# A change to a kernel

A Trainium2 kernel in raw Bass. Each change is traced through the code before it is run; then its result is given, and at the end why.

## The inputs

From the reference program:

~~~python
kernel_name = 'mk_recurrent_d1_jaxref_r8_89405d'
_drawn_inputs = setup_inputs
def setup_inputs(seed: int=0):
    np.random.seed(seed)
    _w = jnp.asarray
    def _L0_attn_setup():
        import jax, jax.numpy as jnp
        import numpy as np
        D = 128
        H = 16
        DH = D // H
        key = jax.random.key(seed)
        ks = jax.random.split(key, 7)
        s = 0.02
        return {'z': jax.random.normal(ks[0], (8, 128, D), dtype=jnp.float32), 'ln_w': jnp.ones((D,), dtype=jnp.float32), 'ln_b': jnp.zeros((D,), dtype=jnp.float32), 'W_qkv': jax.random.normal(ks[1], (D, 3 * D), dtype=jnp.float32) * s, 'b_qkv': jnp.zeros((3 * D,), dtype=jnp.float32), 'W_proj': jax.random.normal(ks[2], (D, D), dtype=jnp.float32) * s, 'b_proj': jnp.zeros((D,), dtype=jnp.float32)}
    _L0_attn_in = _L0_attn_setup()
    def _L0_ffn_setup():
        import jax, jax.numpy as jnp
        import numpy as np
        from jax import lax
        D = 128
        H = 512
        E = 8
        TOPK = 2
        key = jax.random.key(seed)
        ks = jax.random.split(key, 7)
        s = 0.02
        return {'x': jax.random.normal(ks[0], (2, 256, D), dtype=jnp.float32), 'W1': jax.random.normal(ks[1], (E, D, H), dtype=jnp.float32) * s, 'b1': jnp.zeros((E, H), dtype=jnp.float32), 'W2': jax.random.normal(ks[2], (E, H, D), dtype=jnp.float32) * s, 'b2': jnp.zeros((E, D), dtype=jnp.float32), 'Wr': jax.random.normal(ks[3], (D, E), dtype=jnp.float32) * s, 'br': jnp.zeros((E,), dtype=jnp.float32)}
    _L0_ffn_in = _L0_ffn_setup()
    _d = {'L0_attn_z': _L0_attn_in['z'], 'L0_attn_ln_w': _L0_attn_in['ln_w'], 'L0_attn_ln_b': _L0_attn_in['ln_b'], 'L0_attn_W_qkv': _L0_attn_in['W_qkv'], 'L0_attn_b_qkv': _L0_attn_in['b_qkv'], 'L0_attn_W_proj': _L0_attn_in['W_proj'], 'L0_attn_b_proj': _L0_attn_in['b_proj'], 'L0_ffn_W1': _L0_ffn_in['W1'], 'L0_ffn_b1': _L0_ffn_in['b1'], 'L0_ffn_W2': _L0_ffn_in['W2'], 'L0_ffn_b2': _L0_ffn_in['b2'], 'L0_ffn_Wr': _L0_ffn_in['Wr'], 'L0_ffn_br': _L0_ffn_in['br']}
    _x0 = _d['L0_attn_z']
    _d['L0_attn_z'] = jax.random.normal(jax.random.fold_in(jax.random.key(seed), 1), (4, 1024, 128), dtype=_x0.dtype)
    del _x0
    return _d
def setup_inputs(seed=0):
    import zlib
    import numpy as np
    out = dict(_drawn_inputs(seed))
    spreads = {'L0_attn_ln_w': (1.0, 0.6),
     'L0_attn_ln_b': (0.0, 0.8),
     'L0_attn_b_qkv': (0.0, 0.8),
     'L0_attn_b_proj': (0.0, 0.8),
     'L0_ffn_b1': (0.0, 0.8),
     'L0_ffn_b2': (0.0, 0.1),
     'L0_ffn_br': (0.0, 0.1)}
    factors = {'L0_attn_W_qkv': 8.0, 'L0_attn_W_proj': 8.0, 'L0_ffn_W1': 2.961, 'L0_ffn_W2': 2.671}
    for name, (base, spread) in spreads.items():
        noise = np.random.default_rng([zlib.crc32(name.encode()), seed]).standard_normal(out[name].shape)
        drawn = base * np.exp(spread * noise) if base else spread * noise
        out[name] = jnp.asarray(drawn.astype(out[name].dtype))
    for name, factor in factors.items():
        out[name] = (out[name] * factor).astype(out[name].dtype)
    return out
~~~

## The kernel

This version passes the check below. Parts that the changes do not touch are left out, as marked.

~~~python
from contextlib import ExitStack
import concourse.bass as bass
from concourse import mybir
ALU = mybir.AluOpType
ACT = mybir.ActivationFunctionType
AX = mybir.AxisListType
F32 = mybir.dt.float32
F32R = mybir.dt.float32r
BF16 = mybir.dt.bfloat16
I32 = mybir.dt.int32
P = 128
TG = 512
TT = TG // P
PARTS = 3
QROWS = 96
SROWS = QROWS + PARTS
VC = 32
# ... lines 18 to 32 left out
def run_slots(slots, *plans):
    for s in slots:
        for plan, shift in plans:
            for step in plan.get(s + shift, []):
                step()
def attention_and_experts(nc, x, ln_w, ln_b, w_qkv, b_qkv, w_proj, b_proj, w1, b1, w2, b2, w_r, b_r, out):
    B, N, D = x.shape
    E, _, HID = w1.shape
    H = 16
    DH = D // H
    SCALE = float(DH) ** -0.5
    NG = B * N // TG
    HC = HID // P
    HT = E * HC
    KT = N // P
    NT = N // P
    NHEAD = B * H
    HB = 4
    RAW = 8
    NIT = NHEAD // HB
    LAG = 6
    assert D == P and N % TG == 0 and N // TG == 2 and HID % P == 0
    x_g = x.rearrange("b (g t p) d -> (b g) p t d", p=P, t=TT)
    out_g = out.rearrange("b (g t p) d -> (b g) p t d", p=P, t=TT)
    q_dram = nc.dram_tensor("q_parts_dram", (B, D, PARTS, N), BF16, kind="Internal").ap()
    k_dram = nc.dram_tensor("k_parts_dram", (PARTS, B, D, PARTS, N), BF16, kind="Internal").ap()
    w_dram = nc.dram_tensor("expert_w_dram", (NG, TT, E, P), F32, kind="Internal").ap()
    m_dram = nc.dram_tensor("neg_max_dram", (HB, PARTS * NT, P), BF16, kind="Internal").ap()
    q_rows = q_dram.rearrange("b r i t -> (b r i) t")
    k_rows = k_dram.rearrange("j b r i t -> j (b r i) t")
    with ExitStack() as ctx:
# ... lines 64 to 67 left out
        xh = sb("xn_t_hi", [P, NG, TG], F32R)
        xl = sb("xn_t_lo", [P, NG, TG], F32R)
        ffn = sb("ffn_t", [P, NG, TG])
        v_sb = sb("v_sb", [P, B * KT, D])
        q_st = sb("q_stack", [P, HB, N], BF16)
        k_st = sb("k_stack", [P, HB, N], BF16)
        ident = sb("ident", [P, P])
        ident_b = sb("ident_b", [P, P], BF16)
        cols = sb("cols", [P, 64])
        zero8 = sb("zero8", [P, NT])
        mx = sb("neg_max", [P, HB, NT])
        nm = sb("neg_max_rest", [P, HB, NT])
        nmp = sb("neg_max_parts", [P, HB, PARTS, NT], BF16)
# ... lines 81 to 86 left out
        wbc = fs("expert_w_bc", [P, E, TG])
        hh = fs("h_hi", [P, 4, TG], F32R)
        hl = fs("h_lo", [P, 4, TG], F32R)
        h32 = fs("h_full", [P, 2, TG])
        prod = fs("prod", [P, 2, TG])
        acc = fs("acc", [P, TG])
        xz = fs("xz", [P, TT, D])
        xnT = fs("xn_t", [P, TG])
        znT = fs("zn_t", [P, TG])
        qkf = fs("qk_full", [P, 2, TG])
        qkp = fs("qk_parts", [P, 2, PARTS, TG], BF16)
# ... lines 98 to 103 left out
        nwt = fs("newton", [P, 4, TT])
        guess = fs("guess", [P, TT], I32)
        lg = fs("logits", [P, TT, E])
        top = fs("top8", [P, TT, 8])
        rt = fs("router", [P, 6, TT, E])
        rs = fs("router_sum", [P, 2, TT])
        wT = fs("w_t", [TT * E, P])
        rows = acc[0:48, 0:P]
        nmT = wT[0:PARTS * NT, :].bitcast(BF16).rearrange("k (s p) -> k s p", s=2)
# ... lines 113 to 116 left out
        p_sb = ats("p_ring", [P, 4, N])
        v_st = ats("v_stack", [P, HB, KT, VC])
        wp_sb = ats("wp_sb", [P, D])
        o_sb = ats("o_sb", [P, 2, TG])
        o9 = ats("o_sum", [P, 2, NT, DH + 1])
        rden = ats("rden", [P, 2, NT])
        msa = ats("msa", [P, B * NT, D])
        msaT = ats("msa_t", [P, 2, TG])
        y1 = ats("y1", [P, 2, TG])
        y2 = ats("y2", [P, 2, TG])
        x_out = ats("x_out", [P, 2, TT, D])
        att_ctx.close()
        psum = ctx.enter_context(nc.psum_tensor("psum", [P, 8 * TG], F32))
# ... lines 130 to 136 stand in the diff
        def col(i):
            return cols[:, i:i + 1]
        s = {}
        def S(name):
            if name not in s:
# ... lines 142 to 148 stand in the diff
            S(name)
        s_wbc = [sem(f"s_wbc{e}") for e in range(E)]
        def wait(eng, name, it, per, k):
            if isinstance(it, int):
                if it * per + k > 0:
                    eng.wait_ge(S(name), it * per + k)
            else:
                eng.wait_ge(S(name), it * per + k)
# ... lines 157 to 162 left out
        def G(t, g):
            return t[:, g, :] if isinstance(g, int) else t[:, bass.ds(g, 1), :].rearrange("p a t -> p (a t)")
        block = ctx.enter_context(nc.Block())
        def expert_phase(eng, experts, pre, first=None, extra=None):
            full = range(HT)
            def body(g, carry=True):
                plans = [(pre(g + 1), 0), (experts(g), 0)]
                if isinstance(g, int) and g == 0:
                    plans.insert(0, (first or {}, 0))
                if carry:
                    plans.insert(0, (experts(g - 1), HT))
                run_slots(full, *plans)
            body(0, carry=False)
            with eng.Fori(1, NG - 1) as g:
                body(g)
            last = NG - 1
            run_slots(full, (experts(last - 1), HT), (extra or {}, 0), (experts(last), 0))
            run_slots(range(LAG), (extra or {}, HT), (experts(last), HT))
        QP_ST = 6 * 16
# ... lines 182 to 191 left out
        def sp_load_x(sp, g):
            def step():
                wait(sp, "t2", g, 1, 0)
                src = x_g[g] if isinstance(g, int) else x_g[bass.ds(g, 1)].rearrange("a p t d -> (a p) t d")
                sp.dma_start(xz[:, :, :], src).then_inc(S("x"), 16)
            return step
        def sp_pre(sp, g):
            b, half = (g // 2, g % 2)
            def store_w():
                wait(sp, "wT", g, 1, 1)
                dst = w_dram[g] if isinstance(g, int) else w_dram[bass.ds(g, 1)].rearrange("a t e p -> (a t) e p")
                sp.dma_start(dst.rearrange("t e p -> (t e) p"), wT[:, :]).then_inc(S("w_st"), 16)
            def cut(t, bb):
                return t[bb] if isinstance(bb, int) else t[bass.ds(bb, 1)].rearrange("a r i t -> (a r) i t")
            def store_q():
                wait(sp, "qp", g, 2, 1)
                sp.dma_start(cut(q_dram, b)[:, :, tok(half)], qkp[:, 0, :, :]).then_inc(S("qp_st"), 16)
            def store_k():
                wait(sp, "qp", g, 2, 2)
                for j in range(PARTS):
                    dst = cut(k_dram[j], b)[:, :, tok(half)]
                    sp.dma_start(dst[:, 0:PARTS - j, :], qkp[:, 1, j:PARTS, :]).then_inc(S("qp_st"), 16)
                    if j:
                        sp.dma_start(dst[:, PARTS - j:PARTS, :], qkp[:, 1, 0:j, :]).then_inc(S("qp_st"), 16)
            def tok(hf):
                return slice(hf * TG, (hf + 1) * TG) if isinstance(hf, int) else bass.ds(hf * TG, TG)
            return [store_w], [store_q, store_k]
        def sp_wbc(sp, g, e):
            def step():
                if e == 0:
                    wait(sp, "w_st", g, 16, 16)
                wait(sp, "stt", g, E, e + 1 - E)
                src = w_dram[g, :, e, :] if isinstance(g, int) else \
                    w_dram[bass.ds(g, 1), :, e, :].rearrange("a t p -> (a t) p")
                sp.dma_start(wbc[:, e, :].rearrange("p (t c) -> p t c", t=TT), src.partition_broadcast(P))\
                    .then_inc(s_wbc[e], 16)
            return step
        def sp_stage(sp, n, u):
            r0 = n * (DH * PARTS)
            def rows_of(t):
                return t[r0:r0 + DH * PARTS, :] if isinstance(n, int) else t[bass.ds(r0, DH * PARTS), :]
            for j in range(PARTS):
                lo = j * DH * PARTS
                sp.dma_start(q_st[lo:lo + DH * PARTS, u, :], rows_of(q_rows)).then_inc(S(f"st{u}"), 16)
                sp.dma_start(k_st[lo:lo + DH * PARTS, u, :], rows_of(k_rows[j])).then_inc(S(f"st{u}"), 16)
        def sp_att(sp, it, last):
            for u in range(HB):
                m = u + 1
                if not (last and m >= HB):
                    slot, mit = m % HB, it + m // HB
                    wait(sp, "mTc", mit, HB, slot + 1)
                    sp.dma_start(m_dram[slot], nmT[:, slot % 2, :]).then_inc(S("m_st"), 16)
                    wait(sp, "m_st", mit, HB * 16, (slot + 1) * 16)
                    sp.dma_start(q_st[QROWS:SROWS, slot, :],
                                 m_dram[slot].rearrange("(i t) c -> i (t c)", i=PARTS)).then_inc(S(f"m_ld{slot}"), 16)
                if not last:
                    wait(sp, "S", it, HB * 2 * KT, (u + 1) * 2 * KT)
                    sp_stage(sp, (it + 1) * HB + u, u)
        @block.sync
        def _(sp):
            sp_load_x(sp, 0)()
            for r0, r1, src in ((0, HT, b1.rearrange("e (c p) -> (e c) p", p=P)), (HT, HT + E, b2),
# ... lines 254 to 257 left out
                sp.dma_start(rows[r0:r1, :], src).then_inc(S("rows"), 16)
# ... lines 259 to 277 left out
            def body(g):
# ... lines 279 to 282 left out
                if not (isinstance(g, int) and g == NG - 1):
# ... lines 284 to 286 left out
            with sp.Fori(1, NG - 1) as g:
                body(g)
            sp.wait_ge(S("zeros"), 4)
            sp.wait_ge(S("qp_st"), (NG - 1) * QP_ST)
            for u in range(HB):
                sp_stage(sp, u, u)
            body(NG - 1)
            sp.wait_ge(S("qp_st"), NG * QP_ST)
            sp.wait_ge(S("mTc"), 1)
            sp.dma_start(m_dram[0], nmT[:, 0, :]).then_inc(S("m_st"), 16)
            sp.wait_ge(S("m_st"), 16)
            sp.dma_start(q_st[QROWS:SROWS, 0, :], m_dram[0].rearrange("(i t) c -> i (t c)", i=PARTS))\
                .then_inc(S("m_ld0"), 16)
            sp.wait_ge(S("m2"), NG * HT)
            sp.dma_start(wp_sb[:, :], w_proj).then_inc(S("wp"), 16)
            sp_att(sp, 0, False)
            with sp.Fori(1, NIT - 1) as it:
                sp_att(sp, it, False)
            sp_att(sp, NIT - 1, True)
            for g in range(NG):
# ... lines 307 to 312 left out
            for g in (NG - 2, NG - 1):
                wait(sp, "ty", 0, 0, g + 1)
                sp.dma_start(out_g[g], x_out[:, g % 2, :, :]).then_inc(S(f"out{g % 2}"), 16)
            for k in (0, 1):
                sp.wait_ge(S(f"out{k}"), 16 * (NG // 2))
            sp.wait_ge(S("qp_st"), NG * QP_ST)
            sp.wait_ge(S("w_st"), NG * 16)
            sp.wait_ge(S("m_st"), NHEAD * 16)
        @block.gpsimd
        def _(pool):
            for n, t in enumerate((ident, ident_b)):
                pool.memset(t[:, :], 0.0).then_inc(S("pool"), 1)
                pool.wait_ge(S("pool"), n + 1)
                pool.affine_select(out=t[:, :], in_=t[:, :], compare_op=ALU.not_equal, fill=1.0, base=0,
                                   pattern=[[-1, P]], channel_multiplier=1).then_inc(S("ident"), 1)
            ch = Chain(pool, S("apool"))
# ... lines 329 to 335 stand in the diff
                def third(w):
                    def step():
                        wait(pool, "p1", g, 2, w + 1)
# ... lines 339 to 345 stand in the diff
                a, r = mx[:, u, :], nm[:, u, :]
                p = [nmp[:, u, i, :] for i in range(PARTS)]
                ch.mark(pool.tensor_tensor(p[0], a, zero8[:, :], ALU.add))
                ch.sync()
                ch.mark(pool.tensor_tensor(r, a, p[0], ALU.subtract))
# ... lines 351 to 354 left out
            def newton(g, k):
                def step():
                    y, hv, a = (nwt[:, i, :] for i in (1, 2, 3))
                    wait(pool, "guess", g, 2, k)
                    for n in range(NEWTON):
                        ch.mark(pool.tensor_tensor(a, y, y, ALU.mult))
                        ch.sync()
                        ch.mark(pool.tensor_tensor(a, a, hv, ALU.mult))
                        ch.sync()
                        ch.mark(pool.tensor_scalar(a, a, 1.5, None, ALU.add))
                        if n < NEWTON - 1:
                            ch.sync()
                            ch.mark(pool.tensor_tensor(y, y, a, ALU.mult))
                            ch.sync()
                    ch.end()
                    pool.tensor_tensor(y, y, a, ALU.mult).then_inc(S("nwt"), 1)
                return step
            def experts(g):
                def add(e):
                    def step():
                        wait(pool, "stt", g, E, e + 1)
                        if e > 1:
                            wait(pool, "acc", g, E - 1, e - 1)
                        pool.tensor_tensor(acc[:, :], acc[:, :], prod[:, e % 2, :], ALU.add).then_inc(S("acc"), 1)
                    return step
                return {4 * e + 7: [add(e)] for e in range(1, E - 1)}
            run_slots(range(HT), (pre(0), 0))
            expert_phase(pool, experts, pre,
                         first={n - 3: [lambda n=n: weights_lo(pool, n)] for n in range(RAW, 2 * E)},
                         extra={17: [lambda: neg_parts(0, 0)], HT + 1: [lambda: neg_parts(0, 1)]})
            pool.wait_ge(S("m2"), NG * HT)
            pool.memset(v_st[:, :, :, DH + 1:VC], 0.0).then_inc(S("vinit"), 1)
            pool.memset(v_st[:, :, :, DH:DH + 1], 1.0).then_inc(S("vinit"), 1)
            def stage_v(it, u):
                b, h = it // (H // HB), (it % (H // HB)) * HB + u
                wait(pool, "PV", it, HB * KT // 2, (u + 1 - HB) * KT // 2)
                if isinstance(b, int):
                    src = v_sb[:, b * KT:(b + 1) * KT, h * DH:(h + 1) * DH]
                else:
                    src = v_sb[:, bass.ds(b * KT, KT), bass.ds(h * DH, DH)]
                pool.tensor_copy(v_st[:, u, :, 0:DH], src).then_inc(S("vst"), 1)
            def att(it, first, last):
                for u in range(HB):
                    if not (first and u == 0):
# ... lines 399 to 402 left out
                    elif not last:
                        neg_parts(it + 1, m - HB)
            pool.wait_ge(S("vd"), NG)
            stage_v(0, 0)
            att(0, True, False)
            with pool.Fori(1, NIT - 1) as it:
                att(it, False, False)
            att(NIT - 1, False, True)
        @block.scalar
        def _(act):
            act.wait_ge(S("cols_t"), 1)
            act.activation(cols[:, 0:NROW], b7[:, 0:NROW], ACT.Copy).then_inc(S("cols"), 1)
# ... lines 415 to 419 left out
            def pre(g):
                def x_t():
                    wait(act, "t1", g, 1, 1)
                    wait(act, "xl", g, 1, 0)
                    wait(act, "lg", g, 1, 0)
                    act.activation(xnT[:, :], b5[:, :], ACT.Copy).then_inc(S("xnT"), 1)
                def z_t():
                    if isinstance(g, int) and g == 0:
                        act.wait_ge(S("cols"), 1)
                    wait(act, "t2", g, 1, 1)
                    wait(act, "v", g, 1, 0)
                    act.activation(znT[:, :], b6[:, :], ACT.Identity, scale=col(C_LNW), bias=col(C_LNB))\
                        .then_inc(S("znT"), 1)
# ... lines 433 to 441 stand in the diff
                def tanh():
                    wait(act, "dlt", g, 1, 1)
                    act.activation(rt[:, 1, :, :], rt[:, 0, :, :], ACT.Tanh, scale=0.5).then_inc(S("th"), 1)
                def w_t():
# ... lines 446 to 452 stand in the diff
                        wait(act, "h", g, HT, i + 1)
                        wait(act, "m2", g, HT, i - 3)
                        e, c = i // HC, i % HC
                        act.activation(hh[:, i % 4, :], bank[i % 2][:, :], ACT.Gelu, bias=col(C_B1 + i))\
                            .then_inc(S("hh"), 1)
                        wait(act, "hl", g, HT, i - 1)
                        act.activation(h32[:, i % 2, :], bank[i % 2][:, :], ACT.Gelu, bias=col(C_B1 + i))\
# ... lines 460 to 466 stand in the diff
            def hi(ns):
# ... lines 468 to 474 stand in the diff
                act.activation(o_sb[:, u % 2, :], b6[:, :], ACT.Copy).then_inc(S("oe"), 1)
            def att(it, first, last):
                for u in range(HB):
                    for i in range(2 * KT):
                        kt, a = i // 2, i % 2
# ... lines 480 to 486 stand in the diff
                                o_copy(it, u - 1)
                            elif not first:
                                o_copy(it - 1, HB - 1)
                        if i == 5:
                            if u + 1 < HB:
                                neg_max_t(it, u + 1)
                            elif not last:
                                neg_max_t(it + 1, 0)
            att(0, True, False)
            with act.Fori(1, NIT - 1) as it:
                att(it, False, False)
            att(NIT - 1, False, True)
            o_copy(NIT - 1, HB - 1)
            for g in range(NG):
# ... lines 501 to 504 left out
                act.activation(msaT[:, k, :], bank[k][:, :], ACT.Copy).then_inc(S("tmc"), 1)
        @block.tensor
        def _(pe):
            pe.wait_ge(S("ident"), 2)
            pe.wait_ge(S("rows"), 6 * 16)
            pe.transpose(b7[:, 0:NROW], rows[0:NROW, :], ident[0:NROW, 0:NROW]).then_inc(S("cols_t"), 1)
            pe.wait_ge(S("const"), 4 * 16)
            def pre(g):
                def t1():
                    wait(pe, "xn", g, 1, 1)
                    wait(pe, "qf", g, 1, 0)
                    for t in range(TT):
                        m = pe.transpose(b5[:, t * P:(t + 1) * P], xz[:, t, :], ident[:, :])
                    m.then_inc(S("t1"), 1)
                def t2():
                    wait(pe, "zn", g, 1, 1)
                    wait(pe, "kf", g, 1, 0)
                    for t in range(TT):
                        m = pe.transpose(b6[:, t * P:(t + 1) * P], xz[:, t, :], ident[:, :])
                    m.then_inc(S("t2"), 1)
                def logits():
                    wait(pe, "xnT", g, 1, 1)
                    if isinstance(g, int) and g == 0:
                        pe.wait_ge(S("cols"), 1)
                    wait(pe, "vd", g, 1, 0)
                    for t in range(TT):
                        m = pe.matmul(b7[:, t * E:(t + 1) * E], xnT[:, t * P:(t + 1) * P], wr_sb[:, :],
                                      start=True, stop=True)
                    m.then_inc(S("lg"), 1)
                def qk():
                    wait(pe, "znT", g, 1, 1)
                    pe.matmul(b5[:, :], wqkv_sb[:, 0:D], znT[:, :], start=True, stop=True).then_inc(S("q"), 1)
                    pe.matmul(b6[:, :], wqkv_sb[:, D:2 * D], znT[:, :], start=True, stop=True).then_inc(S("k"), 1)
                def w_t():
                    wait(pe, "w", g, 1, 1)
                    pe.transpose(b7[0:TT * E, 0:P], rt[:, 5, :, :].rearrange("p t e -> p (t e)"), ident[:, :])\
                        .then_inc(S("wt"), 1)
                def v():
                    wait(pe, "wT", g, 1, 1)
                    for t in range(TT):
# ... lines 545 to 551 stand in the diff
                        if i == 0:
                            wait(pe, "xl", g, 1, 1)
                        if isinstance(g, int) and g == 0 and i % HC == 0:
                            n = 2 * (i // HC) + 2
                            pe.wait_ge(S("w_lo_v" if n <= RAW else "w_lo_p"), n if n <= RAW else n - RAW)
                        wait(pe, "h32", g, HT, i - 1)
                        e, c = i // HC, i % HC
                        o = bank[i % 2][:, :]
                        ws = slice(c * P, (c + 1) * P)
                        pe.matmul(o, w1h[:, e, ws], G(xh, g), start=True, stop=False)
                        pe.matmul(o, w1l[:, e, ws], G(xh, g), start=False, stop=False)
                        pe.matmul(o, w1h[:, e, ws], G(xl, g), start=False, stop=True).then_inc(S("h"), 1)
                    return step
                def down(i):
                    def step():
                        e, c = i // HC, i % HC
                        if c == 0:
                            wait(pe, "stt", g, E, e - 1)
                        o = bank[2 + e % 2][:, :]
                        ws = slice(c * D, (c + 1) * D)
                        wait(pe, "hh", g, HT, i + 1)
                        pe.matmul(o, w2h[:, e, ws], hh[:, i % 4, :], start=(c == 0), stop=False)
                        pe.matmul(o, w2l[:, e, ws], hh[:, i % 4, :], start=False, stop=False)
                        wait(pe, "hl", g, HT, i + 1)
                        pe.matmul(o, w2h[:, e, ws], hl[:, i % 4, :], start=False, stop=(c == HC - 1))\
                            .then_inc(S("m2"), 1)
                    return step
                plan = {i: [up(i)] for i in range(HT)}
                for i in range(HT):
                    plan.setdefault(i + 2, []).append(down(i))
                return plan
            def max_scores(it, u, t, early=False):
                if t == 0:
                    wait(pe, f"st{u}", it, 96, 96)
                wait(pe, "R", it, HB * NT, u * NT + t - (not early))
                first = 4 if early else 2 + 2 * (t % 2)
                for c in range(2):
# ... lines 589 to 609 stand in the diff
                    wait(pe, "vst", it, HB, u + 1)
                    wait(pe, "oe", it, HB, u)
                wait(pe, "P", it, HB * 2 * KT, u * 2 * KT + 4 * m + 4)
                for g4 in range(4):
                    kt, a = 2 * m + g4 // 2, g4 % 2
                    mm = pe.matmul(b6[VC * g4:VC * (g4 + 1), :], v_st[:, u, kt, :],
# ... lines 616 to 629 stand in the diff
                    prev = (it, u - 1) if u else (it - 1, HB - 1)
                    has_prev = not (first and u == 0)
                    wait(pe, f"m_ld{u}", it, 16, 16)
                    for j in range(KT // 2):
                        def heads_max(t):
                            if u + 2 < HB:
                                max_scores(it, u + 2, t)
# ... lines 637 to 655 stand in the diff
            pe.wait_ge(S("stt"), NG * E)
            pe.wait_ge(S("h32"), NG * HT)
# ... lines 658 to 669 stand in the diff
                    m = pe.transpose(bank[g % 2][:, t * P:(t + 1) * P], msa[:, g * TT + t, :], ident[:, :])
                m.then_inc(S("tm"), 1)
            def project(g):
                if g == 0:
                    pe.wait_ge(S("wp"), 16)
                wait(pe, "tmc", 0, 0, g + 1)
                wait(pe, "y", 0, 0, g - 1)
                pe.matmul(bank[2 + g % 2][:, :], wp_sb[:, :], msaT[:, g % 2, :], start=True, stop=True)\
                    .then_inc(S("tp"), 1)
            def y_turn(g):
                wait(pe, "yg", 0, 0, g + 1)
                wait(pe, "ty", 0, 0, g - 1)
                for t in range(TT):
                    m = pe.transpose(bank[4 + g % 2][:, t * P:(t + 1) * P], y2[:, g % 2, t * P:(t + 1) * P],
                                     ident[:, :])
                m.then_inc(S("tt"), 1)
            pe.wait_ge(S("msa"), NHEAD)
            for g in range(NG + 2):
                if g < NG:
                    msa_turn(g)
                if 1 <= g <= NG:
# ... lines 691 to 694 left out
        def _(dve):
            dve.memset(q_st[64:P, :, :], 0.0).then_inc(S("zeros"), 1)
            dve.memset(k_st[64:QROWS, :, :], 0.0).then_inc(S("zeros"), 1)
            dve.memset(k_st[QROWS:P, :, :], 1.0).then_inc(S("zeros"), 1)
            dve.memset(zero8[:, :], 0.0).then_inc(S("zeros"), 1)
            ch = Chain(dve, S("dve"))
            def guess_rsqrt(k):
                def step():
                    v, y, hv = (nwt[:, i, :] for i in range(3))
                    ch.mark(dve.tensor_scalar(v, mv[:, :, 1], EPS, None, ALU.add))
                    ch.sync()
                    ch.mark(dve.tensor_scalar(guess[:, :], v.bitcast(I32), 1, None, ALU.logical_shift_right))
                    ch.mark(dve.tensor_scalar(hv, v, -0.5, None, ALU.mult))
                    ch.sync()
                    dve.tensor_scalar(y.bitcast(I32), guess[:, :], -1.0, float(RSQRT_GUESS), ALU.mult, ALU.add)\
                        .then_inc(S("guess"), 1)
                return step
            def spread(t0, t1):
                def step():
                    for t in range(t0, t1):
                        i = dve.bn_stats(st1[:, t, :], xz[:, t, :])
                    ch.mark(i)
                return step
# ... lines 718 to 723 left out
            def pre(g):
# ... lines 725 to 728 left out
                def normalise(done):
                    def step():
                        wait(dve, "nwt", g, 2, 1 if done == "xn" else 2)
                        if done == "zn":
                            wait(dve, "t1", g, 1, 1)
                        for t in range(TT):
                            i = dve.tensor_scalar(xz[:, t, :], xz[:, t, :], mv[:, t, 0:1], nwt[:, 1, t:t + 1],
                                                  ALU.subtract, ALU.mult)
                        i.then_inc(S(done), 1)
                    return step
                def high_x():
                    wait(dve, "xnT", g, 1, 1)
                    dve.tensor_copy(G(xh, g), xnT[:, :]).then_inc(S("xh"), 1)
                def low_x():
                    wait(dve, "xh", g, 1, 1)
                    dve.tensor_tensor(G(xl, g), xnT[:, :], G(xh, g).bitcast(F32), ALU.subtract)\
                        .then_inc(S("xl"), 1)
                def router_top():
                    wait(dve, "lg", g, 1, 1)
                    ch.mark(dve.tensor_tensor(lg[:, :, :], b7[:, 0:TT * E].rearrange("p (t e) -> p t e", e=E),
                                              br_bc[:, :].unsqueeze(1).broadcast_to([P, TT, E]), ALU.add))
                    ch.sync()
                    for t in range(TT):
                        i = dve.max(top[:, t, :], lg[:, t, :])
                    ch.mark(i)
                    ch.sync()
                    dve.tensor_tensor(rt[:, 0, :, :], lg[:, :, :], top[:, :, 0:1].broadcast_to([P, TT, E]),
                                      ALU.subtract).then_inc(S("dlt"), 1)
                    ch.mark(dve.tensor_tensor(rt[:, 2, :, :], lg[:, :, :], top[:, :, 1:2].broadcast_to([P, TT, E]),
                                              ALU.is_ge))
                def router_weights():
                    wait(dve, "th", g, 1, 1)
# ... lines 761 to 766 left out
                def router_sum():
# ... lines 768 to 770 left out
                    ch.mark(dve.tensor_reduce(rs[:, 0, :], rt[:, 3, :, :], AX.X, ALU.add))
                    ch.sync()
                    ch.mark(dve.reciprocal(rs[:, 1, :], rs[:, 0, :]))
                def router_done():
                    ch.end()
                    wait(dve, "wt", g, 1, 0)
# ... lines 777 to 782 stand in the diff
                        dve.tensor_copy(qkp[:, w, 1, :], qkf[:, w, :]).then_inc(S("p1"), 1)
                    return step
                def values():
                    wait(dve, "v", g, 1, 1)
                    dst = v_sb[:, g * TT:(g + 1) * TT, :] if isinstance(g, int) else v_sb[:, bass.ds(g * TT, TT), :]
                    dve.tensor_tensor(dst, b7[:, :].rearrange("p (t d) -> p t d", d=D),
                                      bv_bc[:, :].unsqueeze(1).broadcast_to([P, TT, D]), ALU.add)\
                        .then_inc(S("vd"), 1)
# ... lines 791 to 798 stand in the diff
                        wait(dve, "h32", g, HT, i + 1)
                        wait(dve, "m2", g, HT, i - 3)
                        dve.tensor_tensor(hl[:, i % 4, :], h32[:, i % 2, :], hh[:, i % 4, :].bitcast(F32),
                                          ALU.subtract).then_inc(S("hl"), 1)
                    return step
                def combine(e):
                    def step():
                        wait(dve, "m2", g, HT, (e + 1) * HC)
                        if isinstance(g, int):
                            dve.wait_ge(s_wbc[e], 16 * (g + 1))
                        else:
                            dve.wait_ge(s_wbc[e], 16 * g + 16)
                        if e == 0:
                            wait(dve, "acc", g, E - 1, 0)
                        if e > 2:
                            wait(dve, "acc", g, E - 1, e - 2)
                        dst = prod[:, e % 2, :] if e else acc[:, :]
                        dve.scalar_tensor_tensor(dst, bank[2 + e % 2][:, :], col(C_B2 + e), wbc[:, e, :],
                                                 ALU.add, ALU.mult).then_inc(S("stt"), 1)
                    return step
# ... lines 819 to 824 left out
                for i in range(HT):
                    plan.setdefault(i, []).append(low_h(i))
                return plan
            def row_max(it, u, t, early=False):
                wait(dve, "M", it, HB * NT, u * NT + t + 1)
                pair = psum[:, 4 * TG:6 * TG] if early else wide_banks[t % 2]
                dve.tensor_reduce(mx[:, u, t:t + 1], pair, AX.X, ALU.max, negate=True).then_inc(S("R"), 1)
            def lo(ns):
                return [lambda n=n: weights_lo(dve, n) for n in ns]
            def early(u, t):
                return lambda: row_max(0, u, t, early=True)
            run_slots(range(HT), (pre(0), 0), ({12: lo(range(2)), 14: lo([2]), 17: lo([3]), 21: lo(range(4, RAW))}, 0))
# ... lines 837 to 843 stand in the diff
                i.then_inc(S("os"), 1)
                wait(dve, "os", it, HB, u + 1)
                dve.reciprocal(rden[:, u % 2, :], o9[:, u % 2, :, DH]).then_inc(S("rd"), 1)
                wait(dve, "rd", it, HB, u + 1)
                b, h = it // (H // HB), (it % (H // HB)) * HB + u
                dst = msa[:, b * NT:(b + 1) * NT, h * DH:(h + 1) * DH] if isinstance(it, int) else \
                    msa[:, bass.ds(b * NT, NT), bass.ds(h * DH, DH)]
                dve.tensor_tensor(dst, o9[:, u % 2, :, 0:DH], rden[:, u % 2, :].unsqueeze(2)
                                  .broadcast_to([P, NT, DH]), ALU.mult).then_inc(S("msa"), 1)
            def att(it, first, last):
                for u in range(HB):
                    for t in range(NT):
# ... lines 856 to 858 left out
                        elif not last:
                            row_max(it + 1, m - HB, t)
                        if t == 5 and not (first and u == 0):
                            head_out(*((it, u - 1) if u else (it - 1, HB - 1)))
            att(0, True, False)
            with dve.Fori(1, NIT - 1) as it:
                att(it, False, False)
            att(NIT - 1, False, True)
            head_out(NIT - 1, HB - 1)
            def gated(g):
                k = g % 2
                wait(dve, "tp", 0, 0, g + 1)
                dve.scalar_tensor_tensor(y1[:, k, :], bank[2 + k][:, :], col(C_BP), xh[:, g, :].bitcast(F32),
# ... lines 872 to 874 left out
                dve.tensor_tensor(y2[:, k, :], y1[:, k, :], xl[:, g, :].bitcast(F32), ALU.add).then_inc(S("ya"), 1)
# ... lines 876 to 878 left out
            def finish(g):
# ... lines 880 to 883 left out
                dve.tensor_tensor(dst, bank[4 + k][:, :].rearrange("p (t d) -> p t d", d=D), dst, ALU.add)\
                    .then_inc(S("ty"), 1)
            for g in range(NG + 1):
                if g < NG:
# ... lines 888 to 892 left out
def kernel(**inputs):
# ... lines 894 to 899 left out
    for name in _INS:
        a = _np.ascontiguousarray(inputs[name])
        arrays[f"in_{name}_dram"] = a
        args.append(nc.dram_tensor(f"in_{name}_dram", a.shape, _mybir.dt.from_np(a.dtype), kind="ExternalInput").ap())
    shape = inputs["L0_attn_z"].shape
    args.append(nc.dram_tensor("out_0_dram", shape, _mybir.dt.float32, kind="ExternalOutput").ap())
# ... lines 906 to 908 left out
~~~

## The check

Each version is built for the chip and then run in the instruction-level simulator with its race detector on. The run must end, and the outputs must be finite and agree with the reference within bounds. A version can fail by a data race, a semaphore race, a deadlock, NaN or inf, wrong values, a read of memory that it has not written, or a refusal by the build. The simulator fills memory that was never written with NaN and refuses most reads of bytes that still belong to an earlier tile. The race detector takes semaphore waits and drains, with what follows from them, as order. Queue order serves between TensorE's matmuls and transposes, except in the row-tile case below; on another engine it does not order a compute instruction's write after an earlier compute instruction's read, whatever the distance. It also counts as data races, when nothing orders them, two engines on one PSUM bank and 32-partition quadrant, reads included; two matmuls from different row tiles of one tiling mode into one bank and quadrant; and two Pool instructions in which different Q7 cores both read or both write the same 16 partitions, the cores being counted from each operand's start partition. A wait on an engine's compute instruction covers its earlier compute instructions. Most reads of SBUF or PSUM bytes last written under another tensor's name are refused, padding included.

## Change 1, to the kernel above

~~~diff
--- before.py
+++ after.py
@@ -130,7 +130,13 @@
         bank = [psum[:, i * TG:(i + 1) * TG] for i in range(8)]
         wide_banks = [psum[:, (2 + 2 * i) * TG:(4 + 2 * i) * TG] for i in range(2)]
         b5, b6, b7 = bank[5], bank[6], bank[7]
-        m_tr = b7[0:PARTS * NT, 0:P // 2].bitcast(BF16)
+        ring = [bank[0], bank[1], bank[7]]
+        RING = [("P", i) for i in range(2 * KT)]
+        RING.insert(RING.index(("P", 6)), ("mTc", 0))
+        RING.insert(RING.index(("P", 10)), ("os", 0))
+        assert len(RING) % len(ring) == 0
+        def ring_bank(name, i=0):
+            return ring[RING.index((name, i)) % len(ring)]
         C_B1, C_B2 = 0, HT
         C_LNW, C_LNB, C_BQ, C_BK, C_BP = (HT + E + i for i in range(5))
         NROW = HT + E + 5
@@ -142,7 +148,7 @@
                 s[name] = sem("s_" + name)
             return s[name]
         for name in ("const w_raw0 w_raw1 w_raw2 w_raw3 w_raw4 w_raw5 w_raw6 w_raw7 w_hi w_lo_v w_lo_p guess nwt rows ident zeros cols_t cols x xn zn t1 t2 "
-                     "xnT znT xh xl lg dlt th w wt wT w_st qp_st q k v qf kf r1 p1 qp vd "
+                     "xnT znT xh xl lg dlt th w wt wT w_st qp_st q k v qf kf p0 r1 p1 qp vd "
                      "h hh h32 hl m2 stt acc gate dve pool "
                      "S P PV M R nmp mT mTc m_st m_ld0 m_ld1 m_ld2 m_ld3 st0 st1 st2 st3 vst oe ot os msa "
                      "wp adve apool tm tmc tp y ya yg tt ty rd tx0 tx1 out0 out1 vinit tdve").split():
@@ -329,7 +335,7 @@
             def pre(g):
                 def rest(w):
                     def step():
-                        wait(pool, ("qf", "kf")[w], g, 1, 1)
+                        wait(pool, "p0", g, 2, w + 1)
                         pool.tensor_tensor(qkf[:, w, :], qkf[:, w, :], qkp[:, w, 0, :], ALU.subtract)\
                             .then_inc(S("r1"), 1)
                     return step
@@ -339,7 +345,7 @@
                         pool.tensor_tensor(qkp[:, w, 2, :], qkf[:, w, :], qkp[:, w, 1, :], ALU.subtract)\
                             .then_inc(S("qp"), 1)
                     return step
-                return {4: [newton(g, 1)], 12: [newton(g, 2)], 22: [rest(0)], 23: [rest(1)],
+                return {4: [newton(g, 1)], 12: [newton(g, 2)], 23: [rest(0)], 24: [rest(1)],
                         27: [third(0)], 28: [third(1)]}
             def neg_parts(it, u):
                 wait(pool, "R", it, HB * NT, (u + 1) * NT)
@@ -433,9 +439,8 @@
                 def qk(w):
                     def step():
                         wait(act, ("q", "k")[w], g, 1, 1)
-                        wait(act, "qp_st", g, QP_ST, 0)
+                        wait(act, "qp", g, 2, w - 1)
                         bk, bias = ((b5, C_BQ), (b6, C_BK))[w]
-                        act.activation(qkp[:, w, 0, :], bk[:, :], ACT.Identity, bias=col(bias))
                         act.activation(qkf[:, w, :], bk[:, :], ACT.Identity, bias=col(bias))\
                             .then_inc(S(("qf", "kf")[w]), 1)
                     return step
@@ -446,7 +451,7 @@
                     wait(act, "wt", g, 1, 1)
                     wait(act, "w_st", g, 16, 0)
                     act.activation(wT[:, :], b7[0:TT * E, 0:P], ACT.Copy).then_inc(S("wT"), 1)
-                return {9: [x_t], 16: [tanh], 17: [z_t], 20: [qk(0)], 21: [qk(1)], 23: [w_t]}
+                return {9: [x_t], 15: [tanh], 18: [z_t], 21: [qk(0)], 22: [qk(1)], 24: [w_t]}
             def experts(g):
                 def gelu(i):
                     def step():
@@ -460,7 +465,8 @@
                             .then_inc(S("h32"), 1)
                     return step
                 return {i: [gelu(i)] for i in range(HT)}
-            def neg_max_t(it, u):
+            def neg_max_t(it, u, early=False):
+                m_tr = (b7 if early else ring_bank("mTc"))[0:PARTS * NT, 0:P // 2].bitcast(BF16)
                 wait(act, "mT", it, HB, u + 1)
                 wait(act, "m_st", it, HB * 16, (u - 1) * 16)
                 act.activation(nmT[:, u % 2, :], m_tr, ACT.Copy).then_inc(S("mTc"), 1)
@@ -468,7 +474,7 @@
                 return [lambda n=n: weights_hi(n) for n in ns]
             run_slots(range(HT), (pre(0), 0), ({9: hi(range(2)), 12: hi(range(2, RAW))}, 0))
             expert_phase(act, experts, pre, first={n - RAW: hi([n]) for n in range(RAW, 2 * E)},
-                         extra={20: [lambda: (wait(act, "w_st", NG, 16, 0), neg_max_t(0, 0))]})
+                         extra={20: [lambda: (wait(act, "w_st", NG, 16, 0), neg_max_t(0, 0, early=True))]})
             def o_copy(it, u):
                 wait(act, "PV", it, HB * KT // 2, (u + 1) * KT // 2)
                 wait(act, "ot", it, HB, u - 1)
@@ -480,7 +486,7 @@
                         wait(act, "S", it, HB * 2 * KT, u * 2 * KT + i + 1)
                         if i % 4 == 0:
                             wait(act, "PV", it, HB * KT // 2, u * KT // 2 + kt // 2 - 1)
-                        act.activation(p_sb[:, kt % 4, a * TG:(a + 1) * TG], bank[i % 2][:, :], ACT.Exp,
+                        act.activation(p_sb[:, kt % 4, a * TG:(a + 1) * TG], ring_bank("P", i)[:, :], ACT.Exp,
                                        scale=SCALE).then_inc(S("P"), 1)
                         if i == 2:
                             if u:
@@ -545,7 +551,7 @@
                         m = pe.matmul(b7[:, t * P:(t + 1) * P], znT[:, t * P:(t + 1) * P], wqkv_sb[:, 2 * D:3 * D],
                                       start=True, stop=True)
                     m.then_inc(S("v"), 1)
-                return {8: [t1], 11: [logits], 16: [t2], 19: [qk], 22: [w_t], 25: [v]}
+                return {8: [t1], 11: [logits], 17: [t2], 20: [qk], 22: [w_t], 26: [v]}
             def experts(g):
                 def up(i):
                     def step():
@@ -589,21 +595,38 @@
                     m = pe.matmul(bank[first + c][:, :], q_st[0:QROWS, u, t * P:(t + 1) * P],
                                   k_st[0:QROWS, u, c * TG:(c + 1) * TG], start=True, stop=True)
                 m.then_inc(S("M"), 1)
-            def m_t(it, u):
+            def ring_free(it, u, what):
+                at = RING.index(what) - len(ring)
+                n = it * HB + u if isinstance(it, int) else None
+                if n is not None:
+                    skipped = {("os", 0)} if n == 0 else {("mTc", 0)} if n == NHEAD - 1 else ()
+                    while at >= 0 and RING[at] in skipped:
+                        at -= len(ring)
+                name, i = RING[at]
+                u -= at < 0
+                if name == "P":
+                    wait(pe, "P", it, HB * 2 * KT, u * 2 * KT + i + 1)
+                elif name == "mTc":
+                    wait(pe, "mTc", it, HB, u + 2)
+                else:
+                    wait(pe, "os", it, HB, u)
+            def m_t(it, u, early=False):
                 wait(pe, "nmp", it, HB, u + 1)
-                wait(pe, "os", it, HB, u - 2)
+                if not early:
+                    ring_free(it, u - 1, ("mTc", 0))
+                m_tr = (b7 if early else ring_bank("mTc"))[0:PARTS * NT, 0:P // 2].bitcast(BF16)
                 pe.transpose(m_tr, nmp[:, u, :, :].rearrange("p i t -> p (i t)"), ident_b[:, :])\
                     .then_inc(S("mT"), 1)
             def early(u, t):
                 return lambda: max_scores(0, u, t, early=True)
             beside = {2 * n + 1: [early(n // NT, n % NT)] for n in range(2 * NT)}
-            beside[19].append(lambda: m_t(0, 0))
+            beside[19].append(lambda: m_t(0, 0, early=True))
             run_slots(range(HT), (pre(0), 0))
             expert_phase(pe, experts, pre, extra=beside)
             def scores(it, u, i):
                 kt, a = i // 2, i % 2
-                wait(pe, "P", it, HB * 2 * KT, u * 2 * KT + i - 1)
-                pe.matmul(bank[i % 2][:, :], k_st[0:SROWS, u, kt * P:(kt + 1) * P],
+                ring_free(it, u, ("P", i))
+                pe.matmul(ring_bank("P", i)[:, :], k_st[0:SROWS, u, kt * P:(kt + 1) * P],
                           q_st[0:SROWS, u, a * TG:(a + 1) * TG], start=True, stop=True).then_inc(S("S"), 1)
             def pv(it, u, m):
                 if m == 0:
@@ -616,14 +639,14 @@
                                    p_sb[:, kt % 4, a * TG:(a + 1) * TG],
                                    start=(m == 0), stop=(m == KT // 2 - 1), skip_group_check=True)
                 mm.then_inc(S("PV"), 1)
-            def o_t(it, u, last_head=False):
+            def o_t(it, u, final=False):
                 wait(pe, "oe", it, HB, u + 1)
-                if last_head:
-                    wait(pe, "os", it, HB, u)
+                if final:
+                    wait(pe, "P", it, HB * 2 * KT, HB * 2 * KT)
                 else:
-                    wait(pe, "mTc", it, HB, u + 3)
+                    ring_free(it, u + 1, ("os", 0))
                 for j in range(TT):
-                    m = pe.transpose(b7[:, j * P:(j + 1) * P], o_sb[:, u % 2, j * P:(j + 1) * P], ident[:, :])
+                    m = pe.transpose(ring_bank("os")[:, j * P:(j + 1) * P], o_sb[:, u % 2, j * P:(j + 1) * P], ident[:, :])
                 m.then_inc(S("ot"), 1)
             def att(it, first, last):
                 for u in range(HB):
@@ -637,19 +660,19 @@
                             elif not last:
                                 max_scores(it + 1, u + 2 - HB, t)
                         scores(it, u, 4 * j)
-                        if j == 1:
-                            if u + 1 < HB:
-                                m_t(it, u + 1)
-                            elif not last:
-                                m_t(it + 1, 0)
                         heads_max(2 * j)
                         scores(it, u, 4 * j + 1)
                         if j:
                             pv(it, u, j - 1)
                         elif has_prev:
                             pv(*prev, KT // 2 - 1)
+                        if j == 1:
+                            if u + 1 < HB:
+                                m_t(it, u + 1)
+                            elif not last:
+                                m_t(it + 1, 0)
                         if j == 2 and has_prev:
-                            o_t(*prev, last_head=(last and u == HB - 1))
+                            o_t(*prev)
                         scores(it, u, 4 * j + 2)
                         heads_max(2 * j + 1)
                         scores(it, u, 4 * j + 3)
@@ -658,12 +681,13 @@
             pe.wait_ge(S("kf"), NG)
             pe.wait_ge(S("vd"), NG)
             pe.wait_ge(S("R"), 2 * NT)
+            pe.wait_ge(S("mTc"), 1)
             att(0, True, False)
             with pe.Fori(1, NIT - 1) as it:
                 att(it, False, False)
             att(NIT - 1, False, True)
             pv(NIT - 1, HB - 1, KT // 2 - 1)
-            o_t(NIT - 1, HB - 1, last_head=True)
+            o_t(NIT - 1, HB - 1, final=True)
             def msa_turn(g):
                 wait(pe, "tmc", 0, 0, g - 1)
                 for t in range(TT):
@@ -777,6 +801,12 @@
                     dve.tensor_tensor(rt[:, 5, :, :], rt[:, 3, :, :],
                                       rs[:, 1, :].unsqueeze(2).broadcast_to([P, TT, E]), ALU.mult)\
                         .then_inc(S("w"), 1)
+                def first(w):
+                    def step():
+                        wait(dve, ("qf", "kf")[w], g, 1, 1)
+                        wait(dve, "qp_st", g, QP_ST, 0)
+                        dve.tensor_copy(qkp[:, w, 0, :], qkf[:, w, :]).then_inc(S("p0"), 1)
+                    return step
                 def second(w):
                     def step():
                         wait(dve, "r1", g, 2, w + 1)
@@ -791,8 +821,8 @@
                 return {0: [x_here, spread(0, 2)], 1: [spread(2, 4)], 2: [moments], 3: [guess_rsqrt(1)],
                         7: [normalise("xn")], 8: [z_here, spread(0, 2)], 9: [spread(2, 4)], 10: [moments],
                         11: [guess_rsqrt(2), high_x], 12: [low_x], 14: [router_top], 15: [normalise("zn")],
-                        18: [router_weights], 19: [router_sum], 20: [router_done],
-                        25: [second(0)], 26: [second(1)], 27: [values]}
+                        17: [router_weights], 18: [router_sum], 19: [router_done],
+                        22: [first(0)], 23: [first(1)], 26: [second(0)], 27: [second(1)], 29: [values]}
             def experts(g):
                 def low_h(i):
                     def step():
@@ -837,7 +867,7 @@
             expert_phase(dve, experts, pre, extra={2 * n + 2: [early(n // NT, n % NT)] for n in range(2 * NT)})
             def head_out(it, u):
                 wait(dve, "ot", it, HB, u + 1)
-                turned = b7[:, :].rearrange("p (j k a r) -> p a j r k", k=2, a=2, r=VC)
+                turned = ring_bank("os")[:, :].rearrange("p (j k a r) -> p a j r k", k=2, a=2, r=VC)
                 for a in range(2):
                     i = dve.tensor_reduce(o9[:, u % 2, a * TT:(a + 1) * TT, :], turned[:, a, :, 0:DH + 1, :],
                                           AX.X, ALU.add)
~~~

### Trace

1. The hunks in order.
- `m_tr` goes. A ring of banks 0, 1, 7 and an order list `RING` arrive.
- Semaphore `p0` is added.
- Pool: `rest` waits `p0` and moves to slots 23/24.
- ACT: `qk` loses its `qkp[:, w, 0, :]` write and swaps `qp_st` for `qp`. Slots shift.
- `neg_max_t` and the exps take ring banks, and `early=True` keeps b7.
- PE: the `pre` slots shift, `ring_free` is new, and `m_t`, `scores`, `o_t` use it. `m_t` moves behind `pv`. A `mTc` wait precedes `att`.
- DVE: `first(w)` writes `qkp[:, w, 0, :]`, slots shift, and `head_out` reads `ring_bank("os")`.

2. The ring by hand. KT = 1024/128 = 8, so there are 16 P entries. `mTc` goes before P6 and `os` before P10. Indices: P0..P5 = 0..5, mTc = 6, P6..P9 = 7..10, os = 11, P10..P15 = 12..17. 18 % 3 = 0, so the assert holds. Bank 0: P0 P3 mTc P8 P10 P13. Bank 1: P1 P4 P6 P9 P11 P14. Bank 7: P2 P5 P7 os P12 P15.

3. Does PE issue in ring order? For j=1: scores 4, 5, `pv(0)`, `m_t`, scores 6, 7. For j=2: scores 8, 9, `pv(1)`, `o_t`, scores 10, 11. That matches. ACT runs exp 5, then `neg_max_t`, then exp 6, which also matches.

4. Wait values for head n = 4·it+u.
- P3 needs P ≥ 16n+1; P6 waits for P4's exp (16n+5), P7 for P5's (16n+6), P9 for P6's (16n+7).
- P0: `at` = -3 gives P13, u-1, so 16(n-1)+14. At n=0 this is -2 and no wait is emitted.
- `m_t` in head n calls `ring_free` with u equal to n's and waits for P3's exp: 16n+4. For `m_t(it+1, 0)`, u = -1 and the value is 64(it+1)-16+4, which is head 4·it+3. Correct.
- P8 waits mTc ≥ n+2. Count 1 is the early one, and head n's `neg_max_t` gives n+2. Correct.
- `o_t` for head n-1 calls `ring_free(it, u, os)`, giving P7: 16n+8. With `prev=(it-1, 3)` it is 64(it-1)+64+8, the same value.
- P12 waits os ≥ n. `head_out` of head n-1 raises os to n, by an increment on the second reduce, which covers the first.

5. Exceptions. Head 0 has no `o_t`: P12 skips from 11 to 8 and waits for P7's exp, on bank 7. Head 63 has no `m_t`: P8 skips from 6 to 3, P3 on bank 0. The symbolic body covers it = 1..14 and contains neither head.

6. First use. Banks 0 and 1 last held `up` results, and `pe.wait_ge(S("h32"), NG * HT)` frees them. Bank 7 held `values` input (`vd` wait) and the early transpose. Could P2 overwrite the latter while ACT reads it? `pe.wait_ge(S("mTc"), 1)` closes that.

7. The early `m_t` itself has no ring wait. Its b7 was last read by `values` of group 7. It waits `nmp`, and Pool's `neg_parts(0,0)` waits R from `row_max`, issued on DVE after `values`. A wait on an engine's compute instruction covers its earlier compute instructions, so the read is ordered.

8. Early `max_scores` writes banks 4 and 5. Bank 5 was read by ACT `qk(0)` of group 7. PE's `v` waits `wT`, which ACT produces at slot 24, after `qk` at 21 and 22. The order still holds after the shift.

9. Could P12's os wait deadlock? DVE reaches `head_out` after `row_max` t=5, which needs `heads_max(5)`. PE issues that at j=2, before scores 12. `o_t` is earlier too, and its `oe` comes from ACT at i=2, whose PV comes from the previous head's `pv(3)` at j=0. No cycle.

10. Could P8's mTc wait deadlock? `neg_max_t` for head n+1 waits mT (issued before scores 6) and m_st ≥ 16n, the store of head n-1. SP makes that store after the S wait for head n-3. Its own mTc value is n, already reached. `m_t` also follows `pv(0)`, which needs P ≥ 16n+4; ACT reaches exp 3 without anything later. nmp for head n+1 rests on maxima issued in head n-1. It advances.

11. The final `o_t` waits P ≥ 64·16 = 1024, so P15 in bank 7 has been read. `msa_turn` then uses banks 0/1 after `msa` = 64, which follows that `o_t`, so P13 and P14 are read as well.

12. Legality of the bf16 transpose into bank 0: 24 partitions, 128 bf16 elements in 64 words, even count and aligned, the same shape as in b7. Per the Trainium skill's PSUM page such a transpose writes pairs as words, so aligned pairs land correctly. Later scores use `start=True`. ACT is the only reader before P8.

13. The Q/K split. ACT `qk(w)` overwrites `qkf[w]`, whose last users in group g-1 were DVE `first`/`second` and Pool `rest`/`third`. `qp` ≥ 2g+w-1: for w=0, 2g-1 is `third(0)` of g-1; for w=1, 2g is `third(1)`. `third` waited `p1`, so the DVE reads are covered.

14. DVE `first(w)` writes `qkp[:, w, 0, :]` after `qp_st` ≥ g·QP_ST, so all stores of g-1 have landed. Pool's reads of it by `rest` came before `third`, whose `qp` the stores awaited. Slices 1 and 2 of `qkp` follow through r1 and p1, so the removed ACT wait is replaced. `rest` subtracts in place after p0 ≥ 2g+w+1, so `first` has read and written. At g=0: p0 1, 2; r1 1, 2; p1 1, 2; qp 1, 2. The fp32 to bf16 rounding on DVE keeps the same role: first part, then exact remainders. Only SBUF is touched by Pool.

15. Slot order: zn 15, t2 17, znT 18, q/k 20, qf 21, kf 22, p0 22/23, r1 23/24, p1 26/27, qp 27/28. Router: dlt 14, th 15, weights 17, w 19, wt 22, wT 24, v 26, vd 29. Each producer is in an earlier slot, or in the same slot on an engine that does not depend back. In slot 22 PE `w_t` needs only slot 19. Slot 23 Pool: `rest(0)` precedes `add(4)`, and DVE slot 22 needs at most much earlier adds. b7 in `pre`: logits read by 14, `w_t` read by 24, v after `wT`; next logits wait `vd`.

16. SP's body order is in left-out lines; the shift of `wT` by one slot cannot be checked against it, and no printed line shows a cycle.

17. Weighing: no fault found. The riskiest new access is score P12 written into bank 7 right behind DVE's read of the turned output; `wait(pe, "os", it, HB, u)` closes it with value n. Next is P8 in bank 0, closed by mTc ≥ n+2. The version is expected to pass.

Verdict before the run: it passes the check (chance of passing: 88 in 100).

### Result

The version passed the check.

## Why change 1 passed

A near version deadlocked:

~~~text
DeadlockException: Deadlock detected!
simulate(): machine quiescent with 35 timeline(s) still parked — deadlock:
  core 0 I-2361: parked on SemWait { wait: SyncWait { sync_type: semaphore, id: 156, ant_name: Some("s_S"), wait_mode: sem_ge_imm, wait_value: Some(1017), wait_reg: None }, receive_overhead_ns: 4 }
  core 0 I-4772: parked on SemWait { wait: SyncWait { sync_type: semaphore, id: 163, ant_name: Some("s_mTc"), wait_mode: sem_ge_imm, wait_value: Some(65), wait_reg: None }, receive_overhead_ns: 29 }
[cut]
~~~

From that version to this one:

~~~diff
--- before.py
+++ after.py
@@ -598,4 +598,9 @@
             def ring_free(it, u, what):
                 at = RING.index(what) - len(ring)
+                n = it * HB + u if isinstance(it, int) else None
+                if n is not None:
+                    skipped = {("os", 0)} if n == 0 else {("mTc", 0)} if n == NHEAD - 1 else ()
+                    while at >= 0 and RING[at] in skipped:
+                        at -= len(ring)
                 name, i = RING[at]
                 u -= at < 0
@@ -635,7 +640,10 @@
                                    start=(m == 0), stop=(m == KT // 2 - 1), skip_group_check=True)
                 mm.then_inc(S("PV"), 1)
-            def o_t(it, u):
+            def o_t(it, u, final=False):
                 wait(pe, "oe", it, HB, u + 1)
-                ring_free(it, u + 1, ("os", 0))
+                if final:
+                    wait(pe, "P", it, HB * 2 * KT, HB * 2 * KT)
+                else:
+                    ring_free(it, u + 1, ("os", 0))
                 for j in range(TT):
                     m = pe.transpose(ring_bank("os")[:, j * P:(j + 1) * P], o_sb[:, u % 2, j * P:(j + 1) * P], ident[:, :])
@@ -674,4 +682,5 @@
             pe.wait_ge(S("vd"), NG)
             pe.wait_ge(S("R"), 2 * NT)
+            pe.wait_ge(S("mTc"), 1)
             att(0, True, False)
             with pe.Fori(1, NIT - 1) as it:
@@ -679,5 +688,5 @@
             att(NIT - 1, False, True)
             pv(NIT - 1, HB - 1, KT // 2 - 1)
-            o_t(NIT - 1, HB - 1)
+            o_t(NIT - 1, HB - 1, final=True)
             def msa_turn(g):
                 wait(pe, "tmc", 0, 0, g - 1)
~~~

The easiest place to break is the first and last head, where one user of the three-bank ring is missing. Head 63 has no `neg_max_t` after it, so `mTc` ends at 64. P8 follows `("mTc", 0)` in bank 0, and its plain wait is `it * HB + u + 2` = 60 + 3 + 2 = 65.

The near version emitted that wait. The message shows `s_mTc` parked at 65, and `s_S` parked at 1017 = 1008 + 8 + 1, the exp of P8 in head 63, whose score was never issued. That pairing is arithmetic on the printed code; the message does not name the engines.

In this version `{("mTc", 0)} if n == NHEAD - 1` steps back from index 6 to 3, so P8 waits for P3's exp.

The `final` branch closes a second impossible wait. The old `ring_free(it, u + 1, ("os", 0))` at head 63 asks for `P` at 960 + 64 + 8 = 1032, while only 1024 increments exist (not run, since P8 stopped first). For head 0, `{("os", 0)} if n == 0` makes P12 wait for P7's exp; without it the value is 0 and `wait` emits nothing.

The deciding rule, that a wait must not exceed the increments that can ever come, follows from the code and the message.

On a chip. No chip run of this version is shown, and a pass in the simulator leaves that open.

The trace in hindsight. The forecast was right. Step 5 decided it, naming the missing `m_t` of head 63 and `o_t` of head 0 and following both skips to real users of the same bank. Step 11 adds the final wait at 64·16 = 1024. Step 16 left the synchronising engine's body order open, as its lines are not printed; the pass settles that no deadlock arises there in simulation. Step 15's remark on the adds that DVE needs in slot 22 also rests on the expert plan's left-out slots.

To carry over. When a buffer rotates among several kinds of users and each wait is derived from the previous user, compute the waits for the first and last trips, where a user is missing, and compare each value with the total number of increments.
